# A change to a kernel

A Trainium2 kernel in raw Bass. Each change is traced through the code before it is run; then its result is given, and at the end why.

## The inputs

From the reference program:

~~~python
kernel_name = 'mk_seq_preln_d1_jaxref_r8_a20de1'
~~~

The reference program's inputs, by name, type and shape:

~~~text
L0_attn_x: float32 [8, 512, 128]
L0_attn_Wq: float32 [128, 128]
L0_attn_bq: float32 [128]
L0_attn_Wk: float32 [128, 128]
L0_attn_bk: float32 [128]
L0_attn_Wv: float32 [128, 128]
L0_attn_bv: float32 [128]
L0_attn_Wo: float32 [128, 128]
L0_attn_bo: float32 [128]
L0_ffn_Wqkv: float32 [6, 128, 3072]
L0_ffn_q_scale: float32 [6, 64]
L0_ffn_k_scale: float32 [6, 64]
L0_ffn_Wo: float32 [6, 1024, 128]
L0_ffn_ln_g: float32 [6, 128]
L0_ffn_ln_b: float32 [6, 128]
L0_ffn_W1: float32 [6, 128, 682]
L0_ffn_b1: float32 [6, 682]
L0_ffn_W2: float32 [6, 341, 128]
L0_ffn_b2: float32 [6, 128]
~~~

## The kernel

This version passes the check below. Parts that the changes do not touch are left out, as marked.

~~~python
from contextlib import ExitStack
import numpy as np
import concourse.bass as bass
from concourse import mybir
F32 = mybir.dt.float32
BF16 = mybir.dt.bfloat16
ACT = mybir.ActivationFunctionType
ALU = mybir.AluOpType
AX = mybir.AxisListType.X
P = 128
NSEQ, SEQ, DIM = 8, 512, 128
TOK = NSEQ * SEQ
HEADS = 16
EPS = 1e-5
HD1, PADH = 8, 32
GROUPS = HEADS * PADH // P
HPG = P // PADH
QB = SEQ // P
UNITS = GROUPS * QB * HPG
SETS = UNITS // HPG
UNIT_LIST = [(g, b, i) for g in range(GROUPS) for b in range(QB) for i in range(HPG)]
TR_LAG, PV_LAG = 4, 6
N_PROBS = 8
WO_AT, RES_LN_AT, X_LN_AT, Q_AT, K_AT, V_AT, DIAG_AT = 8, 11, 17, 24, 27, 30, 42
V_STEP = 3
DEPTH, HD, WIN = 6, 64, 32
INNER = HEADS * HD
PAIRS = HEADS // 2
HALF_HD = HD // 2
QHEADS = P // HALF_HD
QUADS = HEADS // QHEADS
TOKS = SEQ // 2
STEPS = 2 * QUADS
BLK = 2 * WIN
KEYS = BLK + WIN
NBLK = SEQ // BLK
NB = TOKS // BLK
QK_SCALE = 8.0
DIM_INNER = int(DIM * 4 * 2 / 3)
CHUNKS = [(c, min(P, DIM_INNER - c)) for c in range(0, DIM_INNER, P)]
NC = len(CHUNKS)
MASKED = 1e30
def wait(eng, sem, value):
    if not (isinstance(value, int) and value <= 0):
        eng.wait_ge(sem, value)
def build_stage1(nc, d, res_sb, u_sb):
    with ExitStack() as st:
        def sb(name, shape, dt=F32):
            return st.enter_context(nc.sbuf_tensor(name, shape, dt))
        def sem(name):
            return st.enter_context(nc.semaphore(name))
        bank = [st.enter_context(nc.psum_tensor(f"s1_bank{i}", [P, 512], F32)) for i in range(8)]
# ... lines 53 to 83 left out
        names = ("loaded const_ready mask_ready ln_mean ln_xc ln_sq ln_var ln_log ln_rstd ln_xn proj_done q_ready k_ready "
                 "v_ready diag_done score_done max_done exp_done rden_done probs_done tr_done pt_vector pt_scalar "
                 "pv_done y_ready wo_done res_done").split()
        S = {n: sem("s1_" + n) for n in names}
# ... lines 88 to 93 left out
        def seq_of(t, s):
            return t[:, bass.ds(s * SEQ, SEQ)]
        def sequences(eng, prepare, unit, finish):
            def units(s, par, first=False, last=False):
                for t in range(UNITS):
                    unit(s, par, t, first, last)
# ... lines 100 to 108 left out
        def behind(s, par, t, lag, first):
            u = t - lag
            if u >= UNITS or (u < 0 and first):
                return None
            return (s, par, u) if u >= 0 else (s - 1, 1 - par, UNITS + u)
        def on_vector(u):
            return u % HPG == 0
        def pt(u):
            return S["pt_vector"] if on_vector(u) else S["pt_scalar"]
        def pt_count(s, u):
            if on_vector(u):
                return s * SETS + (u // HPG + 1)
            return s * (SETS * (HPG - 1)) + (u // HPG * (HPG - 1) + u % HPG)
        @block.sync
        def _(sp):
            for dst, src in loads:
                sp.dma_start(dst, src).then_inc(S["loaded"], 16)
        @block.gpsimd
        def _(pool):
            pool.memset(mean_w[:, :], 1.0 / DIM).then_inc(S["const_ready"], 1)
            pool.memset(eps[:, :], EPS).then_inc(S["const_ready"], 1)
            def normalise(s, u):
                n = P * (UNIT_LIST[u][1] + 1)
                pool.wait_ge(S["rden_done"], s * UNITS + (u + 1))
                row = probs[:, u % N_PROBS, 0:n]
                nc.gpsimd.tensor_tensor(row, row, rden[:, u:u + 1].to_broadcast([P, n]), ALU.mult)\
                  .then_inc(S["probs_done"], 1)
            with pool.Fori(0, NSEQ) as s:
                for u in range(UNITS):
                    normalise(s, u)
        def copy_out(eng_wait, copy, s, u, first):
            nb, of_set = UNIT_LIST[u][1] + 1, u // HPG
            eng_wait(S["tr_done"], s * UNITS + (u + 1))
            if not (first and of_set < 2):
                eng_wait(S["pv_done"], s * SETS + (of_set - 1))
            return copy(probs_t[:, of_set % 2, u % HPG, 0:nb, :].rearrange("p b q -> p (b q)"),
                        tr_bank[u % 2][:, 0:nb * P])
# ... lines 146 to 148 left out
            def square(k):
                act.wait_ge(S["ln_xc"], k + 1)
                nc.scalar.activation(sq[:, :], xc[:, :], ACT.Square).then_inc(S["ln_sq"], 1)
            def inverse_std(k):
                act.wait_ge(S["ln_var"], k + 1)
                nc.scalar.activation(rstd[:, :], proj_bank[:, :], ACT.Ln, bias=eps[:, 0:1]).then_inc(S["ln_log"], 1)
                act.wait_ge(S["ln_log"], k + 1)
                nc.scalar.activation(rstd[:, :], rstd[:, :], ACT.Exp, scale=-0.5).then_inc(S["ln_rstd"], 1)
            def keys(s, par):
                act.wait_ge(S["proj_done"], s * (2 + QB) + 2)
                nc.scalar.activation(k_t[:, par, :], proj_bank[:, :], ACT.Identity, bias=bk[:, 0:1])\
                  .then_inc(S["k_ready"], 1)
            def prepare(s, par, k):
                act.wait_ge(S["loaded"], n_loaded)
                act.preload_act_table_set("natural_log_exp_and_others")
                square(k)
                inverse_std(k)
                keys(s, par)
            def finish(s, k):
                square(k)
                inverse_std(k)
# ... lines 170 to 204 left out
        def _(dve):
# ... lines 206 to 208 left out
            def centre(k, src):
                wait(dve, S["ln_xn"], k)
                dve.wait_ge(S["ln_mean"], k + 1)
                nc.vector.tensor_tensor(xc[:, :], src, proj_bank[:, :], ALU.subtract).then_inc(S["ln_xc"], 1)
            def divide(k, dst):
                dve.wait_ge(S["ln_rstd"], k + 1)
                nc.vector.tensor_tensor(dst, xc[:, :], rstd[:, :], ALU.mult).then_inc(S["ln_xn"], 1)
            def queries(s):
                dve.wait_ge(S["proj_done"], s * (2 + QB) + 1)
                nc.vector.tensor_scalar(q_t[:, :], proj_bank[:, :], bq[:, 0:1], -float(HD1) ** -0.5, ALU.add, ALU.mult)\
                  .then_inc(S["q_ready"], 1)
            def values(s, par, b):
                dve.wait_ge(S["proj_done"], s * (2 + QB) + (2 + b + 1))
                nc.vector.tensor_tensor(v[:, par, b, :], proj_bank[:, :], bv[:, :], ALU.add).then_inc(S["v_ready"], 1)
            def diag(s, par, h):
                dve.wait_ge(S["q_ready"], s + 1)
                nc.vector.tensor_scalar(q_diag[:, par, h, :], q_t[:, :], own_rows[:, h:h + 1], None, ALU.mult)\
                  .then_inc(S["diag_done"], 1)
            def residual(s):
                dve.wait_ge(S["wo_done"], s + 1)
                nc.vector.scalar_tensor_tensor(seq_of(res_sb, s), proj_bank[:, :], bo[:, 0:1], seq_of(x_sb, s),
                                               ALU.add, ALU.add).then_inc(S["res_done"], 1)
            def prepare(s, par, k):
                centre(k, seq_of(x_sb, s))
                divide(k, xn[:, :])
                queries(s)
                for b in range(QB):
                    values(s, par, b)
                for h in range(HEADS):
                    diag(s, par, h)
            def finish(s, k):
                residual(s)
                dve.wait_ge(S["res_done"], s + 1)
                centre(k, seq_of(res_sb, s))
                divide(k, seq_of(u_sb, s))
# ... lines 244 to 278 left out
        def _(pe):
# ... lines 280 to 282 left out
            def mean(src):
                nc.tensor.matmul(proj_bank[:, :], mean_w[:, :], src, start=True, stop=True).then_inc(S["ln_mean"], 1)
            def var(k):
                pe.wait_ge(S["ln_sq"], k + 1)
                nc.tensor.matmul(proj_bank[:, :], mean_w[:, :], sq[:, :], start=True, stop=True).then_inc(S["ln_var"], 1)
            def project(w, ready, count):
                pe.wait_ge(ready, count)
                nc.tensor.matmul(proj_bank[:, :], w[:, :], xn[:, :], start=True, stop=True).then_inc(S["proj_done"], 1)
            def values(s, b):
                if b == 0:
                    pe.wait_ge(S["k_ready"], s + 1)
                else:
                    pe.wait_ge(S["v_ready"], s * QB + b)
                nc.tensor.matmul(proj_bank[:, :], xn[:, b * P:(b + 1) * P], wv[:, :], start=True, stop=True)\
                  .then_inc(S["proj_done"], 1)
            def output(s):
                pe.wait_ge(S["y_ready"], s * GROUPS + GROUPS)
                for g in range(GROUPS):
                    last = nc.tensor.matmul(proj_bank[:, :], wo[:, g, :], y_t[:, g, :],
                                            start=(g == 0), stop=(g == GROUPS - 1))
                last.then_inc(S["wo_done"], 1)
            def prepare(s, par, k):
                mean(seq_of(x_sb, s))
                var(k)
                project(wq, S["ln_xn"], k + 1)
                project(wk, S["q_ready"], s + 1)
                for b in range(QB):
                    values(s, b)
            def finish(s, k):
                output(s)
                pe.wait_ge(S["res_done"], s + 1)
                mean(seq_of(res_sb, s))
                var(k)
                pe.wait_ge(S["ln_xn"], k + 1)
            def unit(s, par, t, first, last):
# ... lines 318 to 330 left out
                if of:
                    us, _, u = of
                    pe.wait_ge(S["probs_done"], us * UNITS + (u + 1))
                    if u >= 2:
                        pe.wait_ge(pt(u - 2), pt_count(us, u - 2))
# ... lines 336 to 368 left out
                if t < UNITS and not last:
                    if t == X_LN_AT:
                        if first:
                            pe.wait_ge(S["v_ready"], QB)
                        else:
                            pe.wait_ge(S["ln_log"], 2 * s + 1)
                        mean(seq_of(x_sb, s + 1))
# ... lines 376 to 381 left out
                    if t >= V_AT and (t - V_AT) % V_STEP == 0 and (t - V_AT) // V_STEP < QB:
                        values(s + 1, (t - V_AT) // V_STEP)
            sequences(pe, prepare, unit, finish)
V_UNITS = [(half, j) for half in range(2) for j in range(NBLK)]
V_PER_STEP = len(V_UNITS) // STEPS
LAG_MIX, LAG_NORM, LAG_SCORE, LAG_VALUE = 1, 2, 3, 4
WO_STEP = LAG_VALUE
LN_STEP = WO_STEP + 1
POOL_Q = [(head, head // 2) for head in range(1, QHEADS)]
VECTOR_Q = [(0, 0)] + [(head, 1 - head // 2) for head in range(QHEADS)]
LN_SCALE = 2.0 ** 16
NORM_FLOOR = 1e-24
def build_stage2(nc, d, res_sb, u_sb, out, depth):
    with ExitStack() as st:
        def sb(name, shape, dt=F32):
            return st.enter_context(nc.sbuf_tensor(name, shape, dt))
        def sem(name):
            return st.enter_context(nc.semaphore(name))
        proj_ps = st.enter_context(nc.psum_tensor("s2_proj", [P, 2, 2, TOKS], F32))
        bank = [st.enter_context(nc.psum_tensor(f"s2_bank{i}", [P, 512], F32)) for i in range(2, 8)]
        ss_bank, score_bank, v_bank, y_bank = bank[0], bank[1:3], bank[3:5], bank[5]
        up_bank = [tuple(proj_ps[:, i, :, :].rearrange("p a t -> p (a t)") for i in range(2)),
                   (score_bank[0][:, :], score_bank[1][:, :]), (v_bank[0][:, :], v_bank[1][:, :])]
        wqk = sb("s2_wqk", [P, QUADS, 4, P])
        wv = sb("s2_wv", [P, INNER])
        wo = sb("s2_wo", [P, PAIRS, DIM])
        qk_scale = sb("s2_qk_scale", [P, 4])
        w1 = sb("s2_w1", [P, 2 * DIM_INNER])
        w2 = sb("s2_w2", [P, NC, DIM])
        vec = sb("s2_vec", [P, 2 + 2 * NC + 1])
        ln_g, ln_b, b2 = vec[:, 0:1], vec[:, 1:2], vec[:, 2 + 2 * NC:3 + 2 * NC]
        rot_cos = sb("s2_cos", [P, 2, 2, SEQ])
        rot_sin = sb("s2_sin", [P, 2, 2, SEQ])
        ident = sb("s2_ident", [P, P])
        ident_b = sb("s2_ident_b", [P, P], BF16)
        band_b = sb("s2_band_b", [P, 2, NB * KEYS], BF16)
        same_head = sb("s2_same_head", [P, P])
        mean_w = sb("s2_mean_w", [P, P])
        eps = sb("s2_eps", [P, 1])
        ln_shift = sb("s2_ln_shift", [P, 1])
        xs = sb("s2_xs", [P, WIN + SEQ])
        v = sb("s2_v", [P, 2, NBLK, INNER // 2])
        sq = sb("s2_sq", [P, 2, 2, 2, TOKS])
        by_sin = sb("s2_by_sin", [P, 2, 2, TOKS])
        rotated = sb("s2_rotated", [P, 2, 2, 2, TOKS])
        inv_norm = sb("s2_inv_norm", [P, 2, 2, TOKS])
        q_diag = sb("s2_q_diag", [P, 2, 2, NB, 2, BLK])
        k_t = sb("s2_k", [P, 2, 2, WIN + SEQ])
        neg_max = sb("s2_neg_max", [P, 2, 2, NB])
        den = sb("s2_den", [P, 2, 2, NB])
        rden = sb("s2_rden", [P, 2, 2, NB])
        probs = sb("s2_probs", [P, 2, 2, NB, KEYS])
        probs_t = sb("s2_probs_t", [P, 2, NB, 2, BLK])
        y_t = sb("s2_y", [P, PAIRS, SEQ])
        xf = sb("s2_xf", [P, SEQ])
        xc = sb("s2_xc", [P, SEQ])
        rstd = sb("s2_rstd", [P, SEQ])
        xa = sb("s2_xa", [P, TOK])
        v_flat = v[:, :, :, :].rearrange("p a b n -> p (a b n)")
        gate = [v_flat[:, c * SEQ:(c + 1) * SEQ] for c in range(NC)]
        hid = [[v_flat[:, c * SEQ:(c + 1) * SEQ] for c in range((par + 1) * NC, (par + 2) * NC)] for par in range(2)]
        names = ("const_in consts cast zeroed attn_w ffn_w tables xs_in proj_done sq_done sqadd_done prod_done "
                 "add_done ss_done guard_done log_done inv_done norm_done qd_done score_done max_done exp_done "
                 "rden_done probs_done tr_done pt_done v_mm v_done pv_done y_done wo_done attn_res "
                 "xf_in f_mean f_xc f_sq f_var f_log f_rstd f_xn f_xa f_up f_gate f_hid f_down ffn_res "
                 "sum_done stored").split()
        S = {n: sem("s2_" + n) for n in names}
        N_ATTN_DMA, N_FFN_DMA = 6, 3
        NQP = len(POOL_Q)
        block = st.enter_context(nc.Block())
        def seq_of(t, s):
            return t[:, bass.ds(s * SEQ, SEQ)]
        def steps(eng, l, body):
            for p in range(STEPS):
                body(l, 0, p, True)
            with eng.Fori(1, NSEQ) as s:
                for p in range(STEPS):
                    body(l, s, p, False)
            for p in range(WO_STEP + 1):
                body(l, NSEQ, p, False)
        def live(s, p, lag, first):
            if first:
                return p >= lag
            return p < lag if isinstance(s, int) else True
        def step_no(l, s, p):
            return l * (NSEQ * STEPS) + s * STEPS + p
        def place(p, lag):
            m = (p - lag) % STEPS
            return m // 2, m % 2, m % 2
        @block.sync
        def _(sp):
            sp.dma_start(ident[:, :], d["c_ident"]).then_inc(S["const_in"], 16)
            sp.dma_start(by_sin[:, :, :, :].rearrange("p a b t -> p (a b t)")[:, 0:2 * NB * KEYS], d["c_band"])\
              .then_inc(S["const_in"], 16)
            sp.dma_start(same_head[:, :], d["c_same_head"]).then_inc(S["const_in"], 16)
            sp.wait_ge(S["zeroed"], 3)
            def layer(l, first):
                def of_layer(name):
                    a = d[name]
                    return (a[0:1] if first else a[bass.ds(l, 1)]).rearrange("o p n -> (o p) n")
                if not first:
                    sp.wait_ge(S["attn_res"], l * NSEQ)
                for dst, src in ((wqk[:, :, :, :].rearrange("p a b n -> p (a b n)"), of_layer("f_wqk")),
                                 (wv[:, :], of_layer("f_wv")),
                                 (wo[:, :, :].rearrange("p a n -> p (a n)"), of_layer("f_wo")),
                                 (qk_scale[:, :], of_layer("f_qk_scale")),
                                 (rot_cos[:, :, 0, :], d["c_cos"]), (rot_sin[:, :, 0, :], d["c_sin"])):
                    sp.dma_start(dst, src).then_inc(S["attn_w"], 16)
                def shifted(s):
                    at = s * SEQ if isinstance(s, int) else sp.snap(s * SEQ)
                    if not isinstance(s, int):
                        sp.wait_ge(S["proj_done"], step_no(l, s, 0))
                    sp.dma_start(xs[0:64, WIN:WIN + SEQ], u_sb[0:64, bass.ds(at, SEQ)]).then_inc(S["xs_in"], 16)
                    sp.dma_start(xs[64:128, WIN + 1:WIN + SEQ], u_sb[64:128, bass.ds(at, SEQ - 1)])\
                      .then_inc(S["xs_in"], 16)
                def shifted_ffn(s):
                    at = s * SEQ if isinstance(s, int) else sp.snap(s * SEQ)
                    sp.wait_ge(S["attn_res"], l * NSEQ + s + 1)
                    sp.dma_start(xf[0:64, :], u_sb[0:64, bass.ds(at, SEQ)]).then_inc(S["xf_in"], 16)
                    sp.dma_start(xf[64:128, 1:SEQ], u_sb[64:128, bass.ds(at, SEQ - 1)]).then_inc(S["xf_in"], 16)
                if not first:
                    sp.wait_ge(S["ffn_res"], (l - 1) * NSEQ + 1)
                shifted(0)
                if not first:
                    sp.wait_ge(S["ffn_res"], l * NSEQ)
                for dst, src in ((w1[:, :], of_layer("f_w1")),
                                 (w2[:, :, :].rearrange("p a n -> p (a n)"), of_layer("f_w2")),
                                 (vec[:, :], of_layer("f_vec"))):
                    sp.dma_start(dst, src).then_inc(S["ffn_w"], 16)
                with sp.Fori(1, NSEQ) as s:
                    shifted(s)
                    shifted_ffn(s - 1)
                shifted_ffn(NSEQ - 1)
            layer(0, True)
            if depth > 1:
                with sp.Fori(1, depth) as l:
                    layer(l, False)
            sp.wait_ge(S["sum_done"], 1)
            sp.dma_start(out, res_sb[:, :]).then_inc(S["stored"], 16)
            sp.wait_ge(S["stored"], 16)
        def write_q(eng, p, head, half):
            par = place(p, LAG_NORM)[2]
            src = slice(HALF_HD * head, HALF_HD * (head + 1))
            row = HD * half + HALF_HD * (head % 2)
            return eng.tensor_tensor(
                q_diag[row:row + HALF_HD, par, head // 2, :, head % 2, :],
                rotated[src, par, 0, half, :].rearrange("p (b q) -> p b q", q=BLK),
                inv_norm[src, par, 0, :].rearrange("p (b q) -> p b q", q=BLK), ALU.mult)
        def write_k(eng, p, pair, half):
            quad, toks, par = place(p, LAG_NORM)
            src, dst = slice(HD * pair, HD * (pair + 1)), slice(HD * half, HD * (half + 1))
            at = WIN + toks * TOKS
            return eng.tensor_tensor(k_t[dst, quad % 2, pair, at:at + TOKS], rotated[src, par, 1, half, :],
                                     inv_norm[src, par, 1, :], ALU.mult)
        @block.gpsimd
        def _(pool):
            pool.memset(xs[:, 0:WIN + 1], 0.0).then_inc(S["zeroed"], 1)
            pool.memset(xf[:, 0:1], 0.0).then_inc(S["zeroed"], 1)
            pool.memset(k_t[:, :, :, 0:WIN], 0.0).then_inc(S["zeroed"], 1)
            pool.memset(q_diag[:, :, :, :, :, :].rearrange("p a b c h q -> p (a b c h q)"), 0.0).then_inc(S["consts"], 1)
            pool.memset(mean_w[:, :], 1.0 / DIM).then_inc(S["consts"], 1)
            pool.memset(eps[:, :], EPS).then_inc(S["consts"], 1)
            pool.memset(ln_shift[:, :], 0.5 * float(np.log(LN_SCALE))).then_inc(S["consts"], 1)
            pool.wait_ge(S["consts"], 4)
            def step(l, s, p, first):
                n = step_no(l, s, p)
                def rotate(half):
                    par = place(p, LAG_MIX)[2]
                    nc.gpsimd.tensor_tensor(rotated[:, par, :, half, :], rotated[:, par, :, half, :],
                                            by_sin[:, :, 1 - half, :], (ALU.subtract, ALU.add)[half])\
                      .then_inc(S["add_done"], 1)
                def normalise(h, written):
                    m, par = n - LAG_SCORE, place(p, LAG_SCORE)[2]
                    if written is not None:
                        pool.wait_ge(S["qd_done"], written)
                    pool.wait_ge(S["rden_done"], 2 * m + (h + 1))
                    part = probs[:, par, h, :, :]
                    by = rden[:, par, h, :].unsqueeze(2).to_broadcast([P, NB, KEYS])
                    nc.gpsimd.tensor_tensor(part, part, by, ALU.mult).then_inc(S["probs_done"], 1)
                norm, score = live(s, p, LAG_NORM, first), live(s, p, LAG_SCORE, first)
                def write(i, before, count):
                    m = n - LAG_NORM
                    if before:
                        pool.wait_ge(S[before], count)
                    write_q(nc.gpsimd, p, *POOL_Q[i]).then_inc(S["qd_done"], 1)
                if live(s, p, LAG_MIX, first):
                    m, par = n - LAG_MIX, place(p, LAG_MIX)[2]
                    if not (first and p <= LAG_NORM):
                        pool.wait_ge(S["qd_done"], NQP * (m - 1))
                    pool.wait_ge(S["sq_done"], m + 1)
                    nc.gpsimd.tensor_tensor(sq[:, par, :, 0, :], sq[:, par, :, 0, :], sq[:, par, :, 1, :], ALU.add)\
                      .then_inc(S["sqadd_done"], 1)
                    pool.wait_ge(S["prod_done"], 2 * m + 2)
                    rotate(0)
                    rotate(1)
                if norm:
                    m = n - LAG_NORM
                    pool.wait_ge(S["inv_done"], m + 1)
                    if not (first and p < LAG_NORM + 2):
                        pool.wait_ge(S["score_done"], 2 * m - 2)
                    write(0, "add_done", 2 * (m + (2 if live(s, p, LAG_MIX, first) else 1)))
                if score:
                    normalise(0, NQP * (n - LAG_NORM) + 1 if norm else NQP * step_no(l, s, 0))
                if norm:
                    write(1, *(("probs_done", 2 * (n - LAG_SCORE) + 1) if score else ("qd_done", NQP * m + 1)))
                if score:
                    normalise(1, NQP * (n - LAG_NORM) + 2 if norm else None)
                if norm:
                    write(2, *(("probs_done", 2 * (n - LAG_SCORE) + 2) if score else ("qd_done", NQP * m + 2)))
            with pool.Fori(0, depth) as l:
                pool.wait_ge(S["attn_w"], l * (16 * N_ATTN_DMA) + 16 * N_ATTN_DMA)
                for half in (1, 0):
                    for i in range(2):
                        by = qk_scale[:, 2 * i + half:2 * i + half + 1].to_broadcast([P, SEQ])
                        for t in (rot_cos, rot_sin):
                            nc.gpsimd.tensor_tensor(t[:, i, half, :], t[:, i, 0, :], by, ALU.mult)\
                              .then_inc(S["tables"], 1)
                    if half:
                        pool.wait_ge(S["tables"], l * 8 + 4)
                steps(pool, l, step)
        @block.scalar
        def _(act):
            act.wait_ge(S["consts"], 4)
            def v_unit(l, s, p, i):
                q = p * V_PER_STEP + i
                half, j = V_UNITS[q]
                act.wait_ge(S["v_mm"], (l * NSEQ + s) * len(V_UNITS) + (q + 1))
                nc.scalar.activation(v[0:KEYS, half, j, :], v_bank[i][0:KEYS, :], ACT.Copy).then_inc(S["v_done"], 1)
            def centred_square(f):
                act.wait_ge(S["f_xc"], f + 1)
                nc.scalar.activation(rstd[:, :], xc[:, :], ACT.Square).then_inc(S["f_sq"], 1)
            def inverse_std(f):
                act.wait_ge(S["f_var"], f + 1)
                nc.scalar.activation(rstd[:, :], ss_bank[:, :], ACT.Ln, bias=eps[:, 0:1]).then_inc(S["f_log"], 1)
                act.wait_ge(S["f_log"], f + 1)
                nc.scalar.activation(rstd[:, :], rstd[:, :], ACT.Exp, scale=-0.5).then_inc(S["f_rstd"], 1)
            def step(l, s, p, first):
                n = step_no(l, s, p)
                full = live(s, p, 0, first)
                if p == 0:
                    act.preload_act_table_set("natural_log_exp_and_others")
                f = l * NSEQ + s - 1
                ln = full and not first
                if live(s, p, LAG_VALUE, first):
                    m = n - LAG_VALUE
                    if not (first and p == LAG_VALUE):
                        act.wait_ge(S["pv_done"], m)
                    for h in range(2):
                        act.wait_ge(S["tr_done"], 2 * m + (h + 1))
                        nc.scalar.activation(
                            probs_t[0:KEYS, h, :, :, :].rearrange("p b h q -> p (b h q)"),
                            score_bank[h][0:KEYS, :], ACT.Copy).then_inc(S["pt_done"], 1)
                if full:
                    v_unit(l, s, p, 0)
                if ln and p == LN_STEP + 1:
                    centred_square(f)
                if ln and p == LN_STEP + 2:
                    inverse_std(f)
                if live(s, p, LAG_SCORE, first):
                    m, par = n - LAG_SCORE, place(p, LAG_SCORE)[2]
                    if not (first and p < LAG_SCORE + 2):
                        act.wait_ge(S["tr_done"], 2 * m - 2)
                    for h in range(2):
                        act.wait_ge(S["max_done"], 2 * m + (h + 1))
                        for b in range(NB):
                            last = nc.scalar.activation(probs[:, par, h, b, :],
                                                        score_bank[h][:, b * KEYS:(b + 1) * KEYS], ACT.Exp,
                                                        scale=-1.0, bias=neg_max[:, par, h, b:b + 1],
                                                        accum_out=den[:, par, h, b:b + 1])
                        last.then_inc(S["exp_done"], 1)
                if full:
                    v_unit(l, s, p, 1)
                if live(s, p, LAG_MIX, first):
                    m, par = n - LAG_MIX, place(p, LAG_MIX)[2]
                    act.wait_ge(S["guard_done"], m + 1)
                    nc.scalar.activation(inv_norm[:, par, :, :], inv_norm[:, par, :, :], ACT.Ln, scale=LN_SCALE)\
                      .then_inc(S["log_done"], 1)
                    act.wait_ge(S["log_done"], m + 1)
                    nc.scalar.activation(inv_norm[:, par, :, :], inv_norm[:, par, :, :], ACT.Exp, scale=-0.5,
                                         bias=ln_shift[:, 0:1]).then_inc(S["inv_done"], 1)
                if full:
                    act.wait_ge(S["proj_done"], n + 1)
                    if not (first and p < 2):
                        act.wait_ge(S["ss_done"], n - 1)
                    nc.scalar.activation(sq[:, place(p, 0)[2], :, :, :], proj_ps[:, :, :, :], ACT.Square)\
                      .then_inc(S["sq_done"], 1)
                if live(s, p, LAG_VALUE, first):
                    m = n - LAG_VALUE
                    quad, half, _ = place(p, LAG_VALUE)
                    act.wait_ge(S["pv_done"], m + 1)
                    if p == LAG_VALUE and not first:
                        act.wait_ge(S["wo_done"], l * NSEQ + s)
                    nc.scalar.activation(y_t[:, 2 * quad:2 * quad + 2, half * TOKS:(half + 1) * TOKS],
                                         y_bank[:, :].rearrange("p (a t) -> p a t", a=2), ACT.Copy)\
                      .then_inc(S["y_done"], 1)
            def ffn_gate(f):
                for c, (_, m) in enumerate(CHUNKS):
                    act.wait_ge(S["f_up"], f * NC + (c + 1))
                    nc.scalar.activation(gate[c][0:m, :], up_bank[c][1][0:m, :], ACT.Gelu,
                                         bias=vec[0:m, 2 + NC + c:3 + NC + c]).then_inc(S["f_gate"], 1)
            with act.Fori(0, depth) as l:
                steps(act, l, step)
                f = l * NSEQ + NSEQ - 1
                centred_square(f)
                inverse_std(f)
                act.wait_ge(S["ffn_w"], l * (16 * N_FFN_DMA) + 16 * N_FFN_DMA)
                with act.Fori(0, NSEQ) as s:
                    ffn_gate(l * NSEQ + s)
        @block.vector
        def _(dve):
            dve.wait_ge(S["const_in"], 48)
            nc.vector.tensor_copy(ident_b[:, :], ident[:, :]).then_inc(S["cast"], 1)
            nc.vector.tensor_copy(band_b[:, :, :].rearrange("p a k -> p (a k)"),
                                  by_sin[:, :, :, :].rearrange("p a b t -> p (a b t)")[:, 0:2 * NB * KEYS])\
              .then_inc(S["cast"], 1)
            dve.wait_ge(S["consts"], 4)
            dve.wait_ge(S["cast"], 2)
            def centre(f):
                dve.wait_ge(S["f_mean"], f + 1)
                nc.vector.tensor_tensor(xc[:, :], xf[:, :], ss_bank[:, :], ALU.subtract).then_inc(S["f_xc"], 1)
            def divide(l, s):
                f = l * NSEQ + s
                dve.wait_ge(S["f_rstd"], f + 1)
                nc.vector.tensor_tensor(xc[:, :], xc[:, :], rstd[:, :], ALU.mult).then_inc(S["f_xn"], 1)
                dve.wait_ge(S["ffn_w"], l * (16 * N_FFN_DMA) + 16 * N_FFN_DMA)
                dve.wait_ge(S["f_xn"], f + 1)
                nc.vector.tensor_scalar(seq_of(xa, s), xc[:, :], ln_g, ln_b, ALU.mult, ALU.add).then_inc(S["f_xa"], 1)
            def step(l, s, p, first):
                n = step_no(l, s, p)
                ln = live(s, p, 0, first) and not first
                if ln and p == LN_STEP + 1:
                    centre(l * NSEQ + s - 1)
                norm, score = live(s, p, LAG_NORM, first), live(s, p, LAG_SCORE, first)
                def least(h):
                    m, par = n - LAG_SCORE, place(p, LAG_SCORE)[2]
                    dve.wait_ge(S["score_done"], 2 * m + (h + 1))
                    nc.vector.tensor_reduce(neg_max[:, par, h, :],
                                            score_bank[h][:, 0:NB * KEYS].rearrange("p (b k) -> p b k", k=KEYS),
                                            AX, ALU.min).then_inc(S["max_done"], 1)
                def inverse_sum(h):
                    m, par = n - LAG_SCORE, place(p, LAG_SCORE)[2]
                    dve.wait_ge(S["exp_done"], 2 * m + (h + 1))
                    nc.vector.reciprocal(rden[:, par, h, :], den[:, par, h, :]).then_inc(S["rden_done"], 1)
                if score:
                    least(0)
                if norm:
                    m = n - LAG_NORM
                    dve.wait_ge(S["inv_done"], m + 1)
                    dve.wait_ge(S["add_done"], 2 * m + 2)
                    if not (first and p < LAG_NORM + 2):
                        dve.wait_ge(S["score_done"], 2 * m - 2)
                    for c in range(2):
                        write_k(nc.vector, p, 0, c)
                if score:
                    least(1)
                if norm:
                    for c in range(2):
                        write_k(nc.vector, p, 1, c)
                if score:
                    inverse_sum(0)
                if norm:
                    for head, c in VECTOR_Q[:2]:
                        write_q(nc.vector, p, head, c)
                if live(s, p, LAG_MIX, first):
                    m, par = n - LAG_MIX, place(p, LAG_MIX)[2]
                    dve.wait_ge(S["ss_done"], m + 1)
                    if not (first and p < LAG_MIX + 2):
                        dve.wait_ge(S["norm_done"], m - 1)
                        dve.wait_ge(S["qd_done"], NQP * (m - 1))
                    nc.vector.tensor_scalar(inv_norm[:, par, :, :].rearrange("p a t -> p (a t)"), ss_bank[:, :],
                                            NORM_FLOOR, None, ALU.max).then_inc(S["guard_done"], 1)
                if score:
                    inverse_sum(1)
                if norm:
                    for head, c in VECTOR_Q[2:]:
                        last = write_q(nc.vector, p, head, c)
                    last.then_inc(S["norm_done"], 1)
                if not first and p == WO_STEP:
                    r = l * NSEQ + s
                    dve.wait_ge(S["wo_done"], r)
                    nc.vector.tensor_tensor(seq_of(u_sb, s - 1), y_bank[:, :], seq_of(u_sb, s - 1), ALU.add)\
                      .then_inc(S["attn_res"], 1)
                if ln and p == LN_STEP + 2:
                    divide(l, s - 1)
                if live(s, p, 0, first):
                    _, half, par = place(p, 0)
                    toks = slice(half * TOKS, (half + 1) * TOKS)
                    dve.wait_ge(S["sq_done"], n + 1)
                    if not (first and p < 2):
                        dve.wait_ge(S["norm_done"], n - 1)
                        dve.wait_ge(S["qd_done"], NQP * (n - 1))
                    nc.vector.tensor_tensor(rotated[:, par, :, :, :], proj_ps[:, :, :, :], rot_cos[:, :, :, toks],
                                            ALU.mult).then_inc(S["prod_done"], 1)
                    if not (first and p == 0):
                        dve.wait_ge(S["add_done"], 2 * n)
                    nc.vector.tensor_tensor(by_sin[:, :, :, :], proj_ps[:, :, :, :], rot_sin[:, :, :, toks],
                                            ALU.mult).then_inc(S["prod_done"], 1)
            def ffn_hidden(f, par):
                for c, (_, m) in enumerate(CHUNKS):
                    dve.wait_ge(S["f_gate"], f * NC + (c + 1))
                    nc.vector.scalar_tensor_tensor(hid[par][c][0:m, :], up_bank[c][0][0:m, :], vec[0:m, 2 + c:3 + c],
                                                   gate[c][0:m, :], ALU.add, ALU.mult).then_inc(S["f_hid"], 1)
            def ffn_add(f, s):
                dve.wait_ge(S["f_down"], f + 1)
                nc.vector.scalar_tensor_tensor(seq_of(u_sb, s), y_bank[:, :], b2, seq_of(u_sb, s),
                                               ALU.add, ALU.add).then_inc(S["ffn_res"], 1)
            with dve.Fori(0, depth) as l:
                dve.wait_ge(S["tables"], l * 8 + 8)
                steps(dve, l, step)
# ... lines 791 to 805 left out
        def _(pe):
# ... lines 807 to 809 left out
            def v_unit(l, s, p, i, first):
                q = p * V_PER_STEP + i
                half, j = V_UNITS[q]
                if not (first and p == 0):
                    pe.wait_ge(S["v_done"], (l * NSEQ + s) * len(V_UNITS) + (q - V_PER_STEP + 1))
                nc.tensor.matmul(v_bank[i][0:KEYS, :], xs[:, j * BLK:j * BLK + KEYS],
                                 wv[:, half * (INNER // 2):(half + 1) * (INNER // 2)], start=True, stop=True)\
                  .then_inc(S["v_mm"], 1)
            def ffn_mean(f):
                pe.wait_ge(S["xf_in"], f * 32 + 32)
                nc.tensor.matmul(ss_bank[:, :], mean_w[:, :], xf[:, :], start=True, stop=True).then_inc(S["f_mean"], 1)
            def ffn_var(f):
                pe.wait_ge(S["f_sq"], f + 1)
                nc.tensor.matmul(ss_bank[:, :], mean_w[:, :], rstd[:, :], start=True, stop=True)\
                  .then_inc(S["f_var"], 1)
            def step(l, s, p, first):
                n = step_no(l, s, p)
                full = live(s, p, 0, first)
                if full and p > 0:
                    v_unit(l, s, p, 0, first)
                if live(s, p, LAG_SCORE, first):
                    m = n - LAG_SCORE
                    quad, half, par = place(p, LAG_SCORE)
                    pe.wait_ge(S["norm_done"], m + 1)
                    pe.wait_ge(S["qd_done"], NQP * (m + 1))
                    for h in range(2):
                        if not (first and p == LAG_SCORE):
                            pe.wait_ge(S["pt_done"], 2 * m + (h - 1))
                        nc.tensor.matmul(score_bank[h][:, 0:NB * KEYS], ident_b[:, :], band_b[:, half, :],
# ... lines 839 to 850 left out
                if not first and p == WO_STEP:
                    pe.wait_ge(S["y_done"], step_no(l, s, 0))
                    for a in range(PAIRS):
                        last = nc.tensor.matmul(y_bank[:, :], wo[:, a, :], y_t[:, a, :],
                                                start=(a == 0), stop=(a == PAIRS - 1))
                    last.then_inc(S["wo_done"], 1)
                if full:
                    v_unit(l, s, p, 1, first)
                if live(s, p, LAG_MIX, first):
                    m = n - LAG_MIX
                    pe.wait_ge(S["sqadd_done"], m + 1)
                    if not (first and p == LAG_MIX):
                        pe.wait_ge(S["guard_done"], m)
                    if full and not first and p == LN_STEP + 1:
# ... lines 865 to 867 left out
                    for i in range(2):
                        last = nc.tensor.matmul(ss_bank[:, i * TOKS:(i + 1) * TOKS], same_head[:, :],
                                                sq[:, place(p, LAG_MIX)[2], i, 0, :], start=True, stop=True)
                    last.then_inc(S["ss_done"], 1)
                if full:
# ... lines 873 to 880 left out
                    last.then_inc(S["proj_done"], 1)
                if live(s, p, LAG_VALUE, first):
                    m = n - LAG_VALUE
                    quad, half, _ = place(p, LAG_VALUE)
                    of = l * NSEQ + s - (1 if p < LAG_VALUE else 0)
                    cols = quad // 2
                    pe.wait_ge(S["pt_done"], 2 * m + 2)
# ... lines 888 to 901 left out
                    last.then_inc(S["pv_done"], 1)
                if live(s, p, LAG_SCORE, first):
                    m, par = n - LAG_SCORE, place(p, LAG_SCORE)[2]
                    for h in range(2):
                        pe.wait_ge(S["probs_done"], 2 * m + (h + 1))
                        for b in range(NB):
                            last = nc.tensor.transpose(score_bank[h][0:KEYS, b * P:(b + 1) * P], probs[:, par, h, b, :],
                                                       ident[:, :])
                        last.then_inc(S["tr_done"], 1)
                if full and not first and p in (LN_STEP, LN_STEP + 1):
                    pe.wait_ge(S["guard_done"], n)
                    (ffn_mean if p == LN_STEP else ffn_var)(l * NSEQ + s - 1)
            def ffn_up(f, s, c):
                at, m = CHUNKS[c]
                for i in range(2):
                    last = nc.tensor.matmul(up_bank[c][i][0:m, :], w1[:, i * DIM_INNER + at:i * DIM_INNER + at + m],
                                            seq_of(xa, s), start=True, stop=True)
                last.then_inc(S["f_up"], 1)
            def ffn_down(f, par, first=False):
                if not first:
                    pe.wait_ge(S["ffn_res"], f)
                for c, (_, m) in enumerate(CHUNKS):
                    pe.wait_ge(S["f_hid"], f * NC + (c + 1))
                    last = nc.tensor.matmul(y_bank[:, :], w2[0:m, c, :], hid[par][c][0:m, :],
                                            start=(c == 0), stop=(c == NC - 1))
                last.then_inc(S["f_down"], 1)
            def ffn_step(f, s, par, first=False):
                pe.wait_ge(S["f_xa"], f + 1)
                for c in range(NC):
                    pe.wait_ge(S["f_hid"], (f - 1) * NC + (c + 1))
                    ffn_up(f, s, c)
                ffn_down(f - 1, 1 - par, first)
# ... lines 934 to 949 left out
def program(nc, d, out, depth=DEPTH):
    with ExitStack() as ctx:
        res_sb = ctx.enter_context(nc.sbuf_tensor("res", [P, TOK], F32))
        u_sb = ctx.enter_context(nc.sbuf_tensor("u", [P, TOK], F32))
        build_stage1(nc, d, res_sb, u_sb)
        build_stage2(nc, d, res_sb, u_sb, out, depth)
def shape_constants():
# ... lines 957 to 959 left out
    t = np.arange(SEQ, dtype=f32)
    angle = (t[:, None] * inv_freq[None, :]).astype(f32).astype(np.float64)
    base = ((half + f32(0.4 * HD)) / f32(1.4 * HD)).astype(f32)
    power = ((t - SEQ // 2) / f32(WIN // 2)).astype(f32)
    scale = np.power(base[None, :].astype(np.float64), power[:, None].astype(np.float64))
    cos, sin = np.cos(angle), np.sin(angle)
    def table(a):
        return np.concatenate([a.T] * QHEADS, axis=0)
    rot_cos = np.stack([-QK_SCALE * table(cos * scale), table(cos / scale)], axis=1).astype(f32)
    rot_sin = np.stack([-QK_SCALE * table(sin * scale), table(sin / scale)], axis=1).astype(f32)
    causal = np.where(np.arange(P)[None, :] > np.arange(P)[:, None], f32(MASKED), f32(0))
    q, k = np.arange(BLK)[:, None], np.arange(KEYS)[None, :]
    band = np.where((k >= q) & (k <= q + WIN), f32(0), f32(MASKED))
    band = np.tile(band[None, :, None, None, :], (2, 1, 2, NB, 1))
    band[:, :, 0, 0, :WIN] = MASKED
    heads = np.arange(P) // HALF_HD
    return {
        "c_ident": np.eye(P, dtype=f32), "c_causal": causal.astype(f32),
        "c_band": band.reshape(P, 2 * NB * KEYS).astype(f32), "c_cos": rot_cos, "c_sin": rot_sin,
        "c_own_rows": (np.arange(P)[:, None] // HD1 == np.arange(HEADS)[None, :]).astype(f32),
        "c_same_head": (heads[:, None] == heads[None, :]).astype(f32),
    }
def lay_out(i):
    def pad_heads(w):
        w = np.asarray(w)
        w = w.reshape(w.shape[:-1] + (HEADS, HD1))
        return np.pad(w, [(0, 0)] * (w.ndim - 1) + [(0, PADH - HD1)]).reshape(w.shape[:-2] + (HEADS * PADH,))
# ... lines 987 to 990 left out
    def four(s, half):
        return np.tile(s[:, half * HALF_HD:(half + 1) * HALF_HD], (1, QHEADS))
# ... lines 993 to 995 left out
    arrays = {
        "x": np.asarray(i["L0_attn_x"]).reshape(TOK, DIM).T,
        "a_wq": np.asarray(i["L0_attn_Wq"]), "a_wk": np.asarray(i["L0_attn_Wk"]), "a_wv": pad_heads(i["L0_attn_Wv"]),
        "a_wo": wo.reshape(GROUPS, P, DIM).transpose(1, 0, 2),
        "a_bq": np.asarray(i["L0_attn_bq"])[:, None], "a_bk": np.asarray(i["L0_attn_bk"])[:, None],
        "a_bv": pad_heads(i["L0_attn_bv"]), "a_bo": np.asarray(i["L0_attn_bo"])[:, None],
        "f_wqk": qk_all.reshape(DEPTH, DIM, QUADS * 4 * P),
        "f_wv": np.asarray(i["L0_ffn_Wqkv"])[:, :, 2 * INNER:],
# ... lines 1004 to 1007 left out
        "f_w2": w2.reshape(DEPTH, NC, P, DIM).transpose(0, 2, 1, 3).reshape(DEPTH, P, NC * DIM),
        "f_vec": np.concatenate([np.asarray(i["L0_ffn_ln_g"])[:, :, None], np.asarray(i["L0_ffn_ln_b"])[:, :, None],
                                 b1.transpose(0, 2, 1), np.asarray(i["L0_ffn_b2"])[:, :, None]], axis=2),
    }
    arrays.update(shape_constants())
    return {k: np.ascontiguousarray(v) for k, v in arrays.items()}
def kernel(**inputs):
    import concourse.bacc as bacc
    from concourse.bass_utils import run_bass_kernel_spmd
    arrays = lay_out(inputs)
    nc = bacc.Bacc("TRN2", target_bir_lowering=False, num_devices=1)
    d = {k: nc.dram_tensor(k, a.shape, mybir.dt.from_np(a.dtype), kind="ExternalInput").ap() for k, a in arrays.items()}
    out = nc.dram_tensor("out", (P, TOK), F32, kind="ExternalOutput").ap()
    program(nc, d, out)
    r = run_bass_kernel_spmd(nc, [arrays], core_ids=[0])
    return np.ascontiguousarray(r.results[0]["out"].T).reshape(NSEQ, SEQ, DIM)
~~~

## The check

Each version is built for the chip and then run in the instruction-level simulator with its race detector on. The run must end, and the outputs must be finite and agree with the reference within bounds. A version can fail by a data race, a semaphore race, a deadlock, NaN or inf, wrong values, a read of memory that it has not written, or a refusal by the build. The simulator fills memory that was never written with NaN and refuses most reads of bytes that still belong to an earlier tile. The race detector takes semaphore waits and drains, with what follows from them, as order. Queue order serves between TensorE's matmuls and transposes, except in the row-tile case below; on another engine it does not order a compute instruction's write after an earlier compute instruction's read, whatever the distance. It also counts as data races, when nothing orders them, two engines on one PSUM bank and 32-partition quadrant, reads included; two matmuls from different row tiles of one tiling mode into one bank and quadrant; and two Pool instructions in which different Q7 cores both read or both write the same 16 partitions, the cores being counted from each operand's start partition. A wait on an engine's compute instruction covers its earlier compute instructions. Most reads of SBUF or PSUM bytes last written under another tensor's name are refused, padding included.

## Change 1, to the kernel above

~~~diff
--- before.py
+++ after.py
@@ -579,15 +579,17 @@
                     pool.wait_ge(S["inv_done"], m + 1)
                     if not (first and p < LAG_NORM + 2):
                         pool.wait_ge(S["score_done"], 2 * m - 2)
-                    write(0, "add_done", 2 * (m + (2 if live(s, p, LAG_MIX, first) else 1)))
                 if score:
-                    normalise(0, NQP * (n - LAG_NORM) + 1 if norm else NQP * step_no(l, s, 0))
+                    normalise(0, None if live(s, p, LAG_MIX, first) else
+                              NQP * (n - LAG_NORM) if norm else NQP * step_no(l, s, 0))
                 if norm:
-                    write(1, *(("probs_done", 2 * (n - LAG_SCORE) + 1) if score else ("qd_done", NQP * m + 1)))
+                    write(0, *(("probs_done", 2 * (n - LAG_SCORE) + 1) if score else
+                               ("add_done", 2 * (m + (2 if live(s, p, LAG_MIX, first) else 1)))))
                 if score:
-                    normalise(1, NQP * (n - LAG_NORM) + 2 if norm else None)
+                    normalise(1, NQP * (n - LAG_NORM) + 1 if norm else None)
                 if norm:
-                    write(2, *(("probs_done", 2 * (n - LAG_SCORE) + 2) if score else ("qd_done", NQP * m + 2)))
+                    write(1, *(("probs_done", 2 * (n - LAG_SCORE) + 2) if score else ("qd_done", NQP * m + 1)))
+                    write(2, "qd_done", NQP * m + 2)
             with pool.Fori(0, depth) as l:
                 pool.wait_ge(S["attn_w"], l * (16 * N_ATTN_DMA) + 16 * N_ATTN_DMA)
                 for half in (1, 0):
~~~

### Trace

1. Hunk by hunk (one hunk, the Pool `step`).
- `write(0, "add_done", ...)` leaves its place before the normalises. It touches `q_diag`, `rotated`, `inv_norm` and `qd_done`.
- `normalise(0, ...)` now waits for nothing on `qd_done` when the mix is live, else `NQP * (n - LAG_NORM)`, else the old drained count. It touches `probs`, `rden` and `probs_done`.
- `write(0)` follows, on `probs_done` when score is live, else on the old `add_done` count.
- `normalise(1)` waits for `NQP*(n-2)+1` instead of +2.
- `write(1)` waits on `probs_done` +2 or `qd_done` +1. `write(2)` always waits on `qd_done` `NQP*m+2`.

2. Constants: QHEADS=4, QUADS=4, STEPS=8, NQP=3. `POOL_Q` is (1,0), (2,1), (3,1), so both sources and destinations start at 32, 64 and 96, each with 32 partitions. Counted from the start partition, cores 0 and 1 serve each write. A normalise or rotate starts at 0, so cores 2 to 7 serve partitions 32 to 127. Every change between the two kinds therefore needs a completion wait; the Trainium skill's GPSIMD page says consecutive Pool instructions are no barrier between Q7 cores.

3. Middle trip, s in the loop, all lags live, m=n-2. Is the first 128-row instruction ordered after the previous step's `write(2)`? Step n-1 wrote for m=n-3 and leaves `qd_done` at 3(n-2). The sqadd waits `NQP * (m - 1)` with mix m=n-1, which is 3(n-2). That covers all three writes.

4. Does `normalise(0, None)` need a wait of its own? It follows sqadd, rotate(0) and rotate(1), all starting at partition 0 over 128 rows, so the cores match. Its bytes, `probs` and `rden`, are not touched by those. The earlier writes are already covered by the sqadd wait. Its `rden_done` wait of 2(n-3)+1 remains.

5. `write(0)` lost its `add_done` wait. It reads `rotated` of m, produced by rotates at step n-1, and it changes cores after this step's rotates. It now waits `probs_done` 2(n-3)+1. Is that count reachable early? Each earlier score item adds two, so 2(n-3) stands before this step and only `normalise(0)` makes +1. A wait on it covers the rotates that precede it on Pool. The `inv_done` and `score_done` waits still stand ahead of it.

6. The rest of the chain: `write(0)` makes 3(n-2)+1, which `normalise(1)` waits for. That makes `probs_done` 2(n-3)+2, which `write(1)` waits for. That makes 3(n-2)+2, which `write(2)` waits for. Each link has one possible increment, so no second meets a wait.

7. First trips, s=0: p=1 has the mix only. At p=2, n=2, m=0: no score, so `write(0)` waits `add_done` 2*(0+2)=4, after rotates of items 0 and 1. Then `qd_done` 1 and 2 gate the others. At p=3 sqadd waits 3(2-1)=3, correct; `normalise(0, None)` then waits `rden_done` 1.

8. Last trips, s=NSEQ, l=0: p=0 (n=64) has every lag here live. At p=1 (n=65) the mix is dead, so `normalise(0)` waits 3*63=189; step 64 wrote m=62 and ended at exactly 189. `write(0)` waits `probs_done` 125, the first of item 62. At p=2 only score remains: `NQP * step_no(0,8,0)` = 192, all writes of item 63. The next layer's tables follow full-width normalises. Counts carry over with l*64.

9. Could the later `write(0)` close a cycle? It now needs `inverse_sum(0)` of step n, which needs exp, max and scores of item n-3. The scores wait `qd_done` 3(n-2), finished in step n-1. VectorE reaches `inverse_sum(0)` after `inv_done` and `add_done` of item n-2, both made in step n-1.

`inverse_sum(1)` comes after a guard needing `ss_done` n, hence sqadd, which is Pool's first instruction of the step. VectorE's wait for 3(n-1) comes after both inverse sums. That full count already required a write behind `normalise(1)` before the change, so no consumer gains a dependency on an unfinished stage.

10. Buffer reuse: `q_diag[par]` was last read by scores of item n-4; `score_done` 2m-2 = 2(n-4)+2 still guards it. `rotated` and `inv_norm` are overwritten only after full counts such as `NQP * (n - 1)`, reached by the last write, which covers the earlier ones. Full counts per step stay at three. Operands and shapes are unchanged.

11. The left-out PE score lines are not altered; their printed waits use full multiples of NQP. The riskiest access is `write(0)` reading `rotated` without `add_done`, closed by the `probs_done` wait on the `normalise(0)` issued after the rotates. The forecast is that it passes.

Verdict before the run: it passes the check (chance of passing: 92 in 100).

### Result

The version passed the check.

## Why change 1 passed

A near version deadlocked:

~~~text
DeadlockException: Deadlock detected!
simulate(): machine quiescent with 20 timeline(s) still parked — deadlock:
  core 0 I-11159: parked on SemWait { wait: SyncWait { sync_type: semaphore, id: 150, ant_name: Some("s2_probs_done"), wait_mode: sem_ge_reg, wait_value: None, wait_reg: Some("PE_tmp_11156") }, receive_overhead_ns: 29 }
  core 0 I-7604: parked on SemWait { wait: SyncWait { sync_type: semaphore, id: 158, ant_name: Some("s2_attn_res"), wait_mode: sem_ge_imm, wait_value: Some(8), wait_reg: None }, receive_overhead_ns: 0 }
[cut]
~~~

From that version to this one:

~~~diff
--- before.py
+++ after.py
@@ -581,5 +581,6 @@
                         pool.wait_ge(S["score_done"], 2 * m - 2)
                 if score:
-                    normalise(0, None if live(s, p, LAG_MIX, first) else NQP * step_no(l, s, 0))
+                    normalise(0, None if live(s, p, LAG_MIX, first) else
+                              NQP * (n - LAG_NORM) if norm else NQP * step_no(l, s, 0))
                 if norm:
                     write(0, *(("probs_done", 2 * (n - LAG_SCORE) + 1) if score else
~~~

The easiest place to break is the drain after a layer's last sequence. At s = NSEQ, p = 1 (l = 0, n = 65) the mix is dead, so no sqadd wait covers the previous step's writes. `normalise(0)` must then order itself after those 32-partition writes, which use cores 0 and 1 on partitions that cores 2 to 7 serve in a full-width row.

The line `NQP * (n - LAG_NORM) if norm` asks for 3·63 = 189, exactly what step 64 (item 62) leaves. `write(0)`, `write(1)` and `write(2)` then make 190 to 192.

The near version asked there for `NQP * step_no(l, s, 0)` = 3·64 = 192. Those last three increments come from writes behind that `normalise(0)` on the same queue, so Pool waits for itself. That follows from the code.

The message fits: I-11159 is parked on `s2_probs_done`, which Pool stopped making. I-7604 is parked on `s2_attn_res` at 8, the count `shifted_ffn(NSEQ - 1)` needs in layer 0. Pool's own entry is likely in the cut part.

In ordinary steps `None` is safe because sqadd waits `NQP * (m - 1)` = 3(n-2), and `write(0)` gets its rotates through `probs_done` of a later Pool instruction.

On a chip. No chip run of this version is shown, and a pass in the simulator leaves that open.

The trace in hindsight. The forecast was right. Step 8 decided it: it takes the drain trip n = 65, finds 3·63 = 189 and shows step 64 ending at that count, the very trip on which the near version hung. Steps 3 to 6 close the core changes in ordinary steps, and step 9 closes the cycle through VectorE. Recounted: 3(n-2) at the sqadd, 4 and 3 on the first trips, 125, 189 and 192 on the last. The result settles the doubts of steps 5 and 9: the dropped `add_done` wait leaves no reported race, and the later `write(0)` closes no cycle. Step 11 leaves the unprinted score lines unjudged.

To carry over. When waits are reordered in a software-pipelined step, recount each one on the drain trips where some lags are dead: a count must not include increments that the same in-order queue issues later in that step.
